# A change to a kernel

A Trainium2 kernel in raw Bass. Each change is traced through the code before it is run; then its result is given, and at the end why.

## The inputs

The reference program's inputs, by name, type and shape:

~~~text
x: float32 [6250, 128]
src: int32 [100000]
dst: int32 [100000]
edge_type_200: int32 [100000]
L0_gnn_W_l: float32 [128, 128]
L0_gnn_b_l: float32 [128]
L0_gnn_W_r: float32 [128, 128]
L0_gnn_b_r: float32 [128]
L0_gnn_att: float32 [4, 32]
L0_gnn_bias: float32 [128]
L0_gnn_gamma: float32 [128]
L0_gnn_beta: float32 [128]
L1_gnn_kernel: float32 [128, 128]
L1_gnn_kernel_attention: float32 [256, 1]
L2_gnn_query_kernel: float32 [128, 128]
L2_gnn_query_bias: float32 [128]
L2_gnn_key_kernel: float32 [128, 128]
L2_gnn_key_bias: float32 [128]
L2_gnn_kernel: float32 [128, 128]
L2_gnn_bias: float32 [128]
L3_gnn_rel_emb: float32 [200, 128]
L3_gnn_Wn: float32 [2, 128, 128]
L3_gnn_Wl: float32 [2, 128, 128]
L3_gnn_Wa: float32 [2, 128, 128]
~~~

## The kernel

This version passes the check below. Parts that the changes do not touch are left out, as marked.

~~~python
from contextlib import ExitStack
import itertools
import numpy as np
import concourse.bass as bass
from concourse import mybir
F32 = mybir.dt.float32
F16 = mybir.dt.float16
BF16 = mybir.dt.bfloat16
I16 = mybir.dt.int16
I32 = mybir.dt.int32
ALU = mybir.AluOpType
ACT = mybir.ActivationFunctionType
AX = mybir.AxisListType
P = 128
N, E, D = 6250, 100000, 128
NT = -(-N // P)
NP = NT * P
NW = NP + P
G = 4
RING = 8
T = -(-(E + NP) // (P * G * RING)) * G * RING
# ... lines 22 to 29 left out
TB = T // 8
NBLK = T // TB
# ... lines 32 to 36 left out
CB = 7
BATCHES = NT // CB
# ... lines 39 to 44 left out
class Kit:
    def __init__(self, nc, stack):
        self.nc, self.stack, self.sems = nc, stack, []
    def sb(self, name, shape, dt=F32):
        return self.stack.enter_context(self.nc.sbuf_tensor(name, shape, dt))
    def ps(self, name, shape, dt=F32):
        size = int(np.prod(shape[1:]))
# ... lines 52 to 56 left out
    def sem(self, name):
        if not self.sems:
            self.stack.callback(self.nc.all_engine_barrier)
            self.stack.callback(self.clear)
        sem = self.stack.enter_context(self.nc.semaphore(name))
        self.sems.append(sem.num)
        return sem
# ... lines 64 to 69 left out
def wait_count(eng, sem, value):
    if value > 0:
        eng.wait_ge(sem, value)
def constants(nc, c):
    with ExitStack() as st:
        kit = Kit(nc, st)
        cst_done, cst_int, cst_cast = kit.sem("cst_done"), kit.sem("cst_int"), kit.sem("cst_cast")
# ... lines 77 to 80 left out
        def _(pool):
# ... lines 82 to 85 left out
            pool.iota(tiles[:], pattern=[[TB * P, NBLK]], base=0, channel_multiplier=P).then_inc(cst_int, 1)
# ... lines 87 to 100 left out
def sort_edges(nc, c, w, src, dst, etype, lo_rows, sorted_dst, runs, etype_at):
    KEYS = (DST, SRC)
    with ExitStack() as st:
        kit = Kit(nc, st)
        ent = kit.sb("ent", [P, 3, T], I32)
        part = kit.sb("part", [P, 2, T], I32)
# ... lines 107 to 158 left out
        (filled, loaded, prep, made, turned, turn_copied, rows_out, onehot, counted, off, prefixed, begun, self_off,
         self_oh, self_mm, flag_ps, flagged, unflagged, derived_ps, derived, real_ps, started, run_out, pads_done,
         same_ps, same_done, perm_oh, perm_mm, back_in, back_ps, back_copied, code_done) = (
            kit.sem(f"sort_{n}") for n in
# ... lines 163 to 166 left out
        row_in = [kit.sem(f"sort_row_in{b}") for b in range(4)]
        (turned_lo, hot, hist_done, prefix_done, sum_done, carry_hi_done, carry_done, base_done,
         pick_done, place_done, lo_ps, lo_done) = (
            [kit.sem(f"sort_{n}{k}") for k in (SRC, DST)] for n in
            ("turned_lo", "hot", "hist_done", "prefix_done", "sum_done", "carry_hi_done", "carry_done",
             "base_done", "pick_done", "place_done", "lo_ps", "lo_done"))
        mult_done, split_done, shaped = kit.sem("sort_mult_done"), kit.sem("sort_split_done"), kit.sem("sort_shaped")
        zeroed = kit.sem("sort_zeroed")
        w_cleared, w_loaded, w_turned, w_copied, w_split, w_pieces_in = (
            kit.sem(f"w_{n}") for n in ("cleared", "loaded", "turned", "copied", "split", "pieces_in"))
        rel_zero = kit.sem("w_rel_zero")
        stepped, steps_in, steps_out, rises_done, above_done = (
            kit.sem(f"sort_{n}") for n in ("stepped", "steps_in", "steps_out", "rises_done", "above_done"))
# ... lines 180 to 220 left out
        def _(sp):
# ... lines 222 to 245 left out
            for table, width in pads:
                sp.dma_start(table[NP:NW, :], zero_rows[:, 0:width]).then_inc(w_loaded, 16)
# ... lines 248 to 261 left out
            for r in range(4):
                sp.wait_ge(sent[r], c.pool_count[r])
# ... lines 264 to 467 left out
        def _(dve):
# ... lines 469 to 472 left out
            dve.tensor_single_scalar(part[:], ent[:, 0:2], P - 1, ALU.bitwise_and).then_inc(made, 1)
            dve.wait_ge(made, 1)
            dve.tensor_copy(low[:], part[:]).then_inc(made, 1)
            dve.wait_ge(made, 2)
            dve.tensor_scalar(above[:], low[:], -1.0, 0.5, ALU.mult, ALU.add).then_inc(above_done, 1)
            dve.tensor_single_scalar(part[:], ent[:, 0:2], 7, ALU.arith_shift_right).then_inc(made, 1)
            dve.wait_ge(made, 3)
            dve.tensor_copy(high[:], part[:]).then_inc(made, 1)
# ... lines 481 to 484 left out
            dve.tensor_copy(code[:], code_i[:].bitcast(F16)).then_inc(made, 1)
            dve.wait_ge(made, 8)
            dve.wait_ge(prep, 1 + 5)
            def high_hots(k, s, b, sem):
                n, at = len(blocks(s)), col(s, 0)
                dve.tensor_tensor(hi[:, b, 0:n], replicate(high[:, k, at:at + n], 2, NT),
                                  replicate(wide[:, 0:NT], 1, n), ALU.is_equal).then_inc(sem, 1)
# ... lines 492 to 508 left out
            for i, k in enumerate(KEYS):
# ... lines 510 to 512 left out
            for i, k in enumerate(KEYS):
# ... lines 514 to 552 left out
            for i, k in enumerate(KEYS):
# ... lines 554 to 600 left out
            def permuted(s, part):
                for g in blocks(s):
                    if g // 4 != part:
# ... lines 604 to 688 left out
            dve.tensor_copy(etype_at[:], cols[:, 1])
        @block.gpsimd
        def _(pool):
# ... lines 692 to 718 left out
            for i in range(NT):
                pool.indirect_dma_start(sorted_dst, bass.IndirectOffsetOnAxis(ap=begin_i[:, DST, i:i + 1], axis=0),
                                        pay[:, i, :], None).then_inc(self_sent, 16)
            for s in range(US):
                pool.wait_ge(place_done[DST], s + 1)
                for g in blocks(s):
                    pool.indirect_dma_start(
                        sorted_dst, bass.IndirectOffsetOnAxis(ap=place_i[:, 4 * DST + s % 4, g:g + 1], axis=0),
                        pay[:, col(s, g), :], None).then_inc(sent[s % 4], 16)
def load_step(nc, c, x, slot_rows, tab0):
    with ExitStack() as st:
        kit = Kit(nc, st)
# ... lines 731 to 736 left out
        last_f = kit.sb("last_f", [TB, 2, NBLK])
        last_row = kit.sb("last_row_f", [TB, 2, NBLK])
        srow = kit.sb("slot_row", [TB, 2, NBLK, P], F16)
# ... lines 740 to 747 left out
        ps_last = kit.ps("load_ps_last", [TB, 2, 2, NBLK])
        ps_row = kit.ps("load_ps_row", [TB, G, P])
        x_in = [kit.sem(f"load_x_in{j}") for j in range(BATCHES)]
        (x_zero, turned, xt_done, prod, tab_done, ends, ends_ps, wide_done, wide_in, run_done, slot_ps, placed,
         last_ps, last_done, row_ps, row_done, rows_out, degree, root) = (
            kit.sem(f"load_{n}") for n in
            ("x_zero", "turned", "xt_done", "prod", "tab_done", "ends", "ends_ps", "wide_done", "wide_in", "run_done",
             "slot_ps", "placed", "last_ps", "last_done", "row_ps", "row_done", "rows_out", "degree", "root"))
        bias_ps, bias_done = kit.sem("load_bias_ps"), kit.sem("load_bias_done")
        stored = [kit.sem(f"load_stored{b}") for b in range(2)]
# ... lines 758 to 760 left out
        def _(sp):
            for j in range(BATCHES):
# ... lines 763 to 766 left out
            sp.dma_start(c.x[0:rest, full], x[N - rest:N, :]).then_inc(x_in[BATCHES - 1], 16)
# ... lines 768 to 772 left out
            for j in range(BATCHES):
                sp.wait_ge(tab_done, (j + 1) * CB)
                for table, c0 in ((tab0, 0), (c.win0, D)):
                    sp.dma_start(table[j * CB * P:(j + 1) * CB * P, :].rearrange("(i p) d -> p i d", p=P),
                                 tab[:, j % 2, :, c0:c0 + D]).then_inc(stored[j % 2], 16)
            for b in range(2):
                sp.wait_ge(stored[b], 32 * ((BATCHES + 1 - b) // 2))
            sp.wait_ge(rows_out, 32)
        @block.tensor
        def _(pe):
# ... lines 783 to 794 left out
            for j in range(BATCHES):
                pe.wait_ge(x_in[j], 32 if j == BATCHES - 1 else 16)
                for s, (i0, i1) in enumerate(((0, G), (G, CB))):
# ... lines 798 to 801 left out
                for s, (i0, i1) in enumerate(((0, G), (G, CB))):
# ... lines 803 to 814 left out
            for k in (SRC, DST):
                for b in range(NBLK):
# ... lines 817 to 823 left out
        def _(act):
# ... lines 825 to 828 left out
            for j in range(BATCHES):
                for s, n in enumerate((G, CB - G)):
# ... lines 831 to 834 left out
        def _(dve):
            def evict(j):
                wait_count(dve, stored[j % 2], 32 * (j // 2))
# ... lines 838 to 875 left out
            for j in range(4, BATCHES):
# ... lines 877 to 879 left out
            dve.tensor_tensor(last_row[:], ps_last[:, 1], replicate(c.row_of[:], 1, 2), ALU.add)\
# ... lines 881 to 883 left out
            dve.tensor_copy(c.last_row[:], last_row[:]).then_inc(last_done, 1)
def gather_rows(pool, k, table, index, rows, used, landed):
    q = k % RING
    wait_count(pool, used, k - RING + 1)
    for g in range(G):
# ... lines 889 to 894 stand in the diff
        skip_runtime_bounds_check_because="a tile's first node is a rank among the NP nodes")[1]
def part_table(c, width):
    return c.parts[0:POS * width].rearrange("(r w) -> r w", w=width)
def part_rows(c, width, k):
    return part_table(c, width)[k * G * P:(k + 1) * G * P, :].rearrange("(g p) w -> p g w", p=P)
def carry_masks(dve, c, key, made):
    for b in range(NBLK):
        dve.tensor_single_scalar(c.carry[:, b, b * TB:], c.first_bc[key][0:TB, b * TB:], c.last_node[:, key, b:b + 1],
                                 ALU.is_equal).then_inc(made, 1)
    for b in range(NBLK):
        own = c.carry[:, b, b * TB:(b + 1) * TB]
        dve.wait_ge(made, b + 1)
        dve.tensor_tensor(own, own, c.before[0:TB, 0:TB], ALU.mult).then_inc(made, 1)
def carry_bounds(dve, c, key, last, same, made):
    first, end_slot = c.first_bc[key][0:8, :], c.last_slot[key][0:8, :]
# ... lines 910 to 921 left out
OB = 4
def attention_pass(nc, c, name, key, heads, dot, table, window_table, runs, slot_rows):
    width = D // heads
# ... lines 925 to 928 left out
    index, slot, first = c.neighbour[key], c.slot[key], c.first[key]
    engine = mybir.EngineType
    with ExitStack() as st:
        kit = Kit(nc, st)
        rows = kit.sb(f"{name}_rows", [P, RING, G, rw])
        win = kit.sb(f"{name}_win", [P, WB, G, D])
        row = kit.sb(f"{name}_row", [P, RB, G * P], F16)
# ... lines 936 to 942 left out
        top = kit.sb(f"{name}_top", [hg, 2, P])
# ... lines 944 to 946 left out
        sums = kit.sb(f"{name}_sums", [P, OB, G, w])
# ... lines 948 to 953 left out
        (sel_t_done, z_done, relu_done, leaky_done, prod_done, score_done, score_ps, prefix_done, top_done, diff_done, exp_done,
         weight_ps, weight_done, val_done, sums_ps, sums_done, masks, bounds) = (
            kit.sem(f"{name}_{n}") for n in
# ... lines 957 to 959 left out
        landed, landed_before = c.pool_dma, list(c.pool_count)
        win_in = [kit.sem(f"{name}_win_in{i}") for i in range(WB)]
        row_in, run_in = ([kit.sem(f"{name}_{n}{i}") for i in range(RB)] for n in ("row_in", "run_in"))
        stored = [kit.sem(f"{name}_stored{i}") for i in range(OB)]
# ... lines 964 to 966 left out
        def _(sp):
            for k in range(GROUPS):
# ... lines 969 to 971 left out
                for g in range(G):
                    sp.dma_start(win[:, b, g, :], window_table[bass.ds(starts[g], P), :]).then_inc(win_in[b], 16)
                wait_count(sp, top_done, k - RB + 1)
                sp.dma_start(run[:, m], replicate(runs[k * G:k * G + G], 1, heads)).then_inc(run_in[m], 16)
            for i in range(OB):
                sp.wait_ge(stored[i], 16 * (GROUPS // OB))
        @block.gpsimd
# ... lines 979 to 984 stand in the diff
                if 0 <= k - 2 < GROUPS:
                    j = k - 2
# ... lines 987 to 995 left out
                if k < GROUPS:
# ... lines 997 to 1000 left out
                    if not dot:
                        pe.wait_ge(landed[q], landed_before[q] + 16 * G * (k // RING + 1))
# ... lines 1003 to 1016 left out
        def _(act):
            def fetch_row(k):
                at = slice(k * G * P, (k + 1) * G * P)
                wait_count(act, sel_t_done, k - RB + 1)
                act.dma_start(row[:, k % RB], slot_rows[key:key + 1, at].to_broadcast([P, G * P]))\
# ... lines 1022 to 1024 left out
            for k in range(GROUPS + 5):
                if k + RB - 2 < GROUPS:
                    fetch_row(k + RB - 2)
                if 0 <= k - 5 < GROUPS:
                    j = k - 5
                    act.wait_ge(sums_done, j + 1)
                    act.dma_start(part_rows(c, w, j), sums[:, j % OB]).then_inc(stored[j % OB], 16)
# ... lines 1032 to 1041 left out
                if 0 <= k - 4 < GROUPS:
                    j = k - 4
                    act.wait_ge(sums_ps, j + 1)
                    wait_count(act, stored[j % OB], 16 * (j // OB))
                    act.activation(sums[:, j % OB].rearrange("p (i g) w -> p i (g w)", i=2),
# ... lines 1047 to 1053 left out
        def _(dve):
            carry_bounds(dve, c, key, last, same, bounds)
            if not dot:
                carry_masks(dve, c, key, masks)
            for k in range(-1, GROUPS + 4):
# ... lines 1059 to 1070 left out
                if 0 <= k - 1 < GROUPS:
                    j = k - 1
                    if dot:
                        dve.wait_ge(z_done, j + 1)
                        dve.wait_ge(landed[j % RING], landed_before[j % RING] + 16 * G * (j // RING + 1))
# ... lines 1076 to 1102 left out
                if 0 <= k - 3 < GROUPS:
                    j = k - 3
                    dve.wait_ge(weight_done, j + 1)
                    dve.tensor_tensor(val[:, j % 2, :, 0:D].rearrange("p g (h d) -> p g h d", h=heads),
                                      rows[:, j % RING, :, v0:].rearrange("p g (h d) -> p g h d", h=heads),
                                      replicate(val[:, j % 2, :, D:w], 3, width), ALU.mult).then_inc(val_done, 1)
# ... lines 1109 to 1113 left out
                                      AX.X, ALU.add).then_inc(score_done, 1)
                if 0 <= k - 2 < GROUPS:
# ... lines 1116 to 1121 stand in the diff
    engine = mybir.EngineType
    with ExitStack() as st:
        kit = Kit(nc, st)
        rows = kit.sb("l1_rows", [P, RING, G, w])
        win = kit.sb("l1_win", [P, WB, G, 4])
        row = kit.sb("l1_row", [P, RB, G * P], F16)
# ... lines 1128 to 1131 left out
        sums = kit.sb("l1_sums", [P, OB, G, w])
        ps_x = [kit.ps(f"l1_ps_x{i}", [P, G, 4]) for i in range(2)]
        ps_o = [kit.ps(f"l1_ps_o{i}", [P, 2, 512]) for i in range(2)]
        (sel_t_done, spread_done, add_done, leaky_done, e_done, exp_done, sel_done, sums_ps, sums_done, masks) = (
            kit.sem(f"l1_{n}") for n in
            ("sel_t_done", "spread_done", "add_done", "leaky_done", "e_done", "exp_done", "sel_done", "sums_ps",
             "sums_done", "masks"))
        landed, landed_before = c.pool_dma, list(c.pool_count)
        win_in = [kit.sem(f"l1_win_in{i}") for i in range(WB)]
        row_in = [kit.sem(f"l1_row_in{i}") for i in range(RB)]
        stored = [kit.sem(f"l1_stored{i}") for i in range(OB)]
        block = st.enter_context(nc.Block())
        @block.sync
        def _(sp):
            for k in range(GROUPS):
# ... lines 1147 to 1149 left out
                for g in range(G):
                    sp.dma_start(win[:, b, g, :], window_table[bass.ds(starts[g], P), :]).then_inc(win_in[b], 16)
            for i in range(OB):
                sp.wait_ge(stored[i], 16 * (GROUPS // OB))
        @block.gpsimd
# ... lines 1155 to 1160 stand in the diff
                if k < GROUPS:
                    b = k % WB
# ... lines 1163 to 1177 left out
        def _(act):
            def fetch_row(k):
                at = slice(k * G * P, (k + 1) * G * P)
                wait_count(act, sel_t_done, k - RB + 1)
                act.dma_start(row[:, k % RB], slot_rows[key:key + 1, at].to_broadcast([P, G * P]))\
# ... lines 1183 to 1185 left out
            for k in range(GROUPS + 4):
                if k + RB - 2 < GROUPS:
                    fetch_row(k + RB - 2)
                if 0 <= k - 4 < GROUPS:
                    j = k - 4
                    act.wait_ge(sums_done, j + 1)
                    act.dma_start(part_rows(c, w, j), sums[:, j % OB]).then_inc(stored[j % OB], 16)
                if 0 <= k - 3 < GROUPS:
                    j = k - 3
                    act.wait_ge(sums_ps, j + 1)
                    wait_count(act, stored[j % OB], 16 * (j // OB))
                    act.activation(sums[:, j % OB].rearrange("p (i g) w -> p i (g w)", i=2),
# ... lines 1198 to 1204 left out
        def _(dve):
            carry_masks(dve, c, key, masks)
            for k in range(-1, GROUPS + 2):
# ... lines 1208 to 1213 left out
                if 0 <= k - 1 < GROUPS:
                    j = k - 1
                    dve.wait_ge(spread_done, j + 1)
                    dve.wait_ge(landed[j % RING], landed_before[j % RING] + 16 * G * (j // RING + 1))
# ... lines 1218 to 1237 left out
                if 0 <= k - 1 < GROUPS:
                    j = k - 1
                    dve.wait_ge(leaky_done, j + 1)
# ... lines 1241 to 1246 stand in the diff
    index, real_slot = c.neighbour[key], c.real_slot[key]
    with ExitStack() as st:
        kit = Kit(nc, st)
        rows = kit.sb(f"{name}_rows", [P, RING, G, D])
        sel = kit.sb(f"{name}_sel", [P, 2, G, P])
        sums = kit.sb(f"{name}_sums", [P, OB, G, w])
# ... lines 1253 to 1259 stand in the diff
        landed, landed_before = c.pool_dma, list(c.pool_count)
        stored = [kit.sem(f"{name}_stored{i}") for i in range(OB)]
        block = st.enter_context(nc.Block())
        @block.sync
        def _(sp):
            for j in range(GROUPS):
                sp.wait_ge(sums_done, j + 1)
                sp.dma_start(part_rows(c, w, j), sums[:, j % OB]).then_inc(stored[j % OB], 16)
            for i in range(OB):
                sp.wait_ge(stored[i], 16 * (GROUPS // OB))
        @block.gpsimd
# ... lines 1271 to 1276 stand in the diff
                pe.wait_ge(sel_done, k + 1)
                wait_count(pe, sums_done, k - 1)
                if types is not None:
                    for g in range(G):
                        pe.matmul(ps_c[k % 2][:, g], sel16[:, k % 2, g], kind[:, k % 2, g], start=True, stop=True)
                pe.wait_ge(landed[k % RING], landed_before[k % RING] + 16 * G * (k // RING + 1))
# ... lines 1283 to 1286 left out
        def _(act):
            for k in range(GROUPS):
                act.wait_ge(sums_ps, k + 1)
                wait_count(act, stored[k % OB], 16 * (k // OB))
                if types is not None:
                    act.activation(sums[:, k % OB].bitcast(F16)[:, :, 2 * D:4 * D], ps_c[k % 2], ACT.Copy)
                act.activation(sums[:, k % OB, :, 0:D], ps_o[k % 2], ACT.Copy).then_inc(sums_done, 1)
        @block.vector
        def _(dve):
            if types is not None:
                carry_masks(dve, c, key, masks)
                for b in range(NBLK):
                    dve.wait_ge(masks, NBLK + b + 1)
                    dve.tensor_copy(c.carry16[:, b, b * TB:], c.carry[:, b, b * TB:])
            for k in range(GROUPS):
                wait_count(dve, sums_ps, k - 1)
                for g in range(G):
                    at = k * G + g
                    if types is not None:
                        dve.tensor_single_scalar(kind[:, k % 2, g], c.iota16[:], types[:, at:at + 1], ALU.is_equal)
                        dve.tensor_single_scalar(sel16[:, k % 2, g], c.iota16[:, 0:P], real_slot[:, at:at + 1],
                                                 ALU.is_equal)
                    ins = dve.tensor_single_scalar(sel[:, k % 2, g], c.iota16[:, 0:P], real_slot[:, at:at + 1],
# ... lines 1310 to 1315 stand in the diff
    rel = stage in ("rel0", "rel1")
    norm = stage != "rel0"
    own = stage in ("dot", "rel0")
    tw = 0 if weight is None else D if own else D + 5 if stage == "gat" else weight.shape[-1]
    part = part_table(c, w)
    with ExitStack() as st:
        kit = Kit(nc, st)
        name = f"n_{stage}"
        hw = D if rel else w
        FB = 2 if stage == "rel0" else 3
# ... lines 1326 to 1332 stand in the diff
        if stage == "rel0":
            spare = c.by_src[:].rearrange("p a t -> p (a t)")
# ... lines 1335 to 1339 left out
        b_at = kit.sb(f"{name}_b", [P, 1 if stage == "rel0" else 2, cb, D]) if stage in ("gat", "rel0", "rel1") else None
        b = [b_at[:, 0], b_at[:, 0 if stage == "rel0" else 1]] if b_at is not None else None
# ... lines 1342 to 1344 left out
        std = kit.sb(f"{name}_std", [P, 2, 2, cb])
        shift = kit.sb(f"{name}_shift", [P, 2, cb])
# ... lines 1347 to 1353 stand in the diff
            back = kit.sb(f"{name}_back", [heads, T + 1])
            most = kit.sb(f"{name}_most", [heads, T])
            gap = kit.sb(f"{name}_gap", [heads, 2, T])
            factor = kit.sb(f"{name}_factor", [TB, 2, NBLK, heads])
# ... lines 1358 to 1361 left out
        ps_f = bank_a[0][0:TB, 0:2 * NBLK * heads].rearrange("t (i b h) -> t i b h", i=2, b=NBLK) if heads else None
# ... lines 1363 to 1366 left out
        ps_count = bank_a[3].bitcast(F16).rearrange("p (g t n) -> p g t n", g=G, t=2)
        n_po = 3 if stage == "rel0" else 4
        po = bank_a[0:n_po]
        (head_in, patched, patch_out, carry_ps, tops_ps, tops_done, edge, bound, gap_done, exp_done_t, factor_ps,
         factor_done, scaled, types_ps, types_done) = (
            kit.sem(f"{name}_{n}") for n in
            ("head_in", "patched", "patch_out", "carry_ps", "tops_ps", "tops_done", "edge", "bound", "gap_done",
             "tail_exp", "factor_ps", "factor_done", "scaled", "types_ps", "types_done"))
        (den_done, inv_done, ratio_done, shift_done, scaled_x, gamma_done, affine_done, below_done, exp_done,
         elu_done, sum_done, x_done, rrelu_done) = (
            kit.sem(f"{name}_{n}") for n in
            ("den_done", "inv_done", "ratio_done", "shift_done", "scaled_x", "gamma_done", "affine_done",
             "below_done", "exp_done", "elu_done", "sum_done", "x_done", "rrelu_done"))
        stats_done, moments_done, std_done, rstd_done = ([kit.sem(f"{name}_{n}{u}") for u in range(2)] for n in
                                                         ("stats_done", "moments_done", "std_done", "rstd_done"))
        (turned, xt_done, prod, tab_done, self_done, counts_ps, counts_done, agg_ps, agg_added, agg_done) = (
            kit.sem(f"{name}_{n}") for n in
            ("turned", "xt_done", "prod", "tab_done", "self_done", "counts_ps", "counts_done", "agg_ps", "agg_added",
             "agg_done"))
# ... lines 1386 to 1392 stand in the diff
        def pieces(j):
            return enumerate(((0, G), (G, size[j])))
        def batch(of, j):
# ... lines 1396 to 1405 stand in the diff
                if stage == "rel0":
                    wait_count(pool, counts_ps, 2 * (j - FB + 1))
                for i in range(size[j]):
                    n = begin[j] + i
                    pool.indirect_dma_start(fin[:, j % FB, i], None, part,
                                            bass.IndirectOffsetOnAxis(ap=c.node_row[:, key, n:n + 1], axis=0))\
                        .then_inc(landed[j], 16)
        @block.sync
        def _(sp):
            heads_of = part.rearrange("(b t p) w -> t b p w", t=TB, p=P)[:, :, 0, 0:hw]
# ... lines 1416 to 1418 left out
            for j in range(BATCHES):
                rows = slice(begin[j] * P, begin[j + 1] * P)
                if weight is not None:
                    sp.wait_ge(tab_done, begin[j + 1])
                    for table, c0, c1 in outputs:
                        sp.dma_start(table[rows, :].rearrange("(i p) d -> p i d", p=P), tab[:, j % 2, 0:size[j], c0:c1])\
                          .then_inc(stored[j % 2], 16)
                else:
                    sp.wait_ge(x_done, j + 1)
                    full, rest = min(size[j], N // P - begin[j]), N % P
                    sp.dma_start(out[begin[j] * P:(begin[j] + full) * P, :].rearrange("(i p) d -> p i d", p=P),
                                 c.own[:, begin[j]:begin[j] + full]).then_inc(stored[0], 16)
                    if full < size[j]:
                        sp.dma_start(out[N - rest:N, :], c.own[0:rest, begin[j] + full]).then_inc(stored[0], 16)
            if weight is not None:
                for i in range(2):
                    sp.wait_ge(stored[i], 16 * len(outputs) * ((BATCHES + 1 - i) // 2))
            else:
                sp.wait_ge(stored[0], 16 * (BATCHES + 1))
        @block.tensor
        def _(pe):
            if heads:
# ... lines 1441 to 1445 left out
                for i in range(2):
                    for t in range(NBLK):
                        mm = pe.transpose(ps_f[:, i, t], gap[:, i, t * TB:(t + 1) * TB], c.ident[0:heads, 0:heads])
# ... lines 1449 to 1456 stand in the diff
                    for h, (c0, c1) in enumerate(((0, 512), (512, T))):
                        for i in range(NBLK):
# ... lines 1459 to 1465 left out
            for i in range(NBLK):
                cols = slice(i % 2 * (w if not rel else D), (i % 2 + 1) * (w if not rel else D))
                for k in range(i + 1):
                    mm = pe.matmul(ps_carry[:, i // 2, cols], c.carry[:, k, i * TB:(i + 1) * TB],
                                   last_in[:, k, 0:D] if rel else last_in[:, k], start=k == 0,
                                   stop=k == i and not rel)
                if rel:
                    if stage == "rel0":
                        pe.wait_ge(types_done, 4)
                    for t in range(2):
                        mm = pe.matmul(ps_carry[:, i // 2, cols], c.types_carry[:, t, i * TB:(i + 1) * TB],
# ... lines 1477 to 1483 stand in the diff
                    for i in range(i0, i1):
                        of = fin[:, j % FB, i].bitcast(F16)
# ... lines 1486 to 1490 left out
                    for i in range(i0, i1):
                        n = begin[j] + i
                        wait_count(pe, agg_done, n - 1)
                        for t in range(2):
                            mm = pe.matmul(ps_agg[n % 2], count_t[:, i - i0, t],
                                           c.rel_w[:, t].rearrange("r l d -> r (l d)"), start=t == 0, stop=t == 1)
                        mm.then_inc(agg_ps, 1)
            def products(j):
                pe.wait_ge(x_done, j + 1)
                of = a[:, j % 2] if stage == "rel0" else c.x[:, begin[j]:begin[j + 1]]
# ... lines 1501 to 1514 left out
            for t in range(BATCHES + 1):
                if stage == "rel0" and t < BATCHES:
# ... lines 1517 to 1520 left out
        def _(act):
# ... lines 1522 to 1530 left out
            if stage == "rel0":
                for t in range(2):
                    for h, (c0, c1) in enumerate(((0, 512), (512, T))):
# ... lines 1534 to 1536 left out
            def by_type(j):
                for s, (i0, i1) in pieces(j):
# ... lines 1539 to 1541 left out
                    act.activation(count_t[:, 0:i1 - i0], ps_count[:, 0:i1 - i0], ACT.Copy).then_inc(counts_done, 1)
                    for i in range(i0, i1):
                        n = begin[j] + i
                        act.wait_ge(agg_added, n + 1)
                        act.activation(c.rel1[:, n], ps_agg[n % 2][:, D:2 * D], ACT.Copy).then_inc(agg_done, 1)
            def products(j):
                for s, (i0, i1) in pieces(j):
                    act.wait_ge(turned, 2 * j + s + 1)
                    wait_count(act, prod, begin[j] - (size[j - 1] - G) * (1 - s) if j else 0)
                    act.activation(xt[:, s, 0:i1 - i0], px[s][:, 0:i1 - i0], ACT.Copy).then_inc(xt_done, 1)
                wait_count(act, stored[j % 2], 16 * len(outputs) * (j // 2))
                if stage == "gat" and j == 0:
                    act.wait_ge(filled, 1)
                for i in range(size[j]):
# ... lines 1556 to 1572 left out
            def deviation(j, u):
                act.wait_ge(moments_done[u], j + 1)
                act.activation(batch(std[:, u], j), moments[:, u, j % 2, 0:size[j], 1], ACT.Sqrt, bias=c.eps[:])\
                   .then_inc(std_done[u], 1)
            def center(j):
                act.wait_ge(shift_done, j + 1)
                for i in range(size[j]):
# ... lines 1580 to 1582 left out
            def exponent(j):
                act.wait_ge(affine_done, j + 1)
                act.activation(batch(a, j), b[j % 2][:, 0:size[j]], ACT.Relu, scale=-1.0).then_inc(below_done, 1)
                act.wait_ge(below_done, j + 1)
                act.activation(batch(a, j), batch(a, j), ACT.Exp, scale=-1.0).then_inc(exp_done, 1)
            for t in range(BATCHES + 2):
                here, late, later = (0 <= t - lag < BATCHES for lag in range(3))
                if stage == "gat":
# ... lines 1591 to 1599 left out
                elif stage == "rel0":
# ... lines 1601 to 1604 left out
                elif stage == "rel1":
# ... lines 1606 to 1613 left out
        def _(dve):
            if stage == "gat":
                dve.memset(tab[:], 1.0).then_inc(filled, 1)
            if heads:
# ... lines 1618 to 1635 left out
                                       ALU.add, ALU.max).then_inc(bound, 1)
                dve.wait_ge(bound, 5)
# ... lines 1638 to 1645 stand in the diff
                    parts_of = rows[:, :, 0:D].rearrange("t b (h d) -> t b h d", h=heads)
                    dve.tensor_tensor(parts_of, parts_of, replicate(factor[:, i], 3, D // heads), ALU.mult)\
# ... lines 1648 to 1651 left out
            for i in range(NBLK // 2):
                dve.wait_ge(carry_ps, 2 * i + 2)
                to = head[:, 2 * i:2 * i + 2]
# ... lines 1655 to 1661 stand in the diff
                    dve.bn_stats(stats[:, u, i], a[:, j % 2, i]).then_inc(stats_done[u], 1)
                dve.wait_ge(stats_done[u], begin[j + 1])
                for i in range(size[j]):
# ... lines 1665 to 1670 left out
            def normalise(j):
                inverse(j, 1)
                for i in range(size[j]):
                    n = begin[j] + i
                    to = c.own[:, n] if stage == "rel1" else c.x[:, n]
# ... lines 1676 to 1690 left out
            def first_half(j):
                of = arrived(j)
                if stage == "gat":
# ... lines 1694 to 1696 left out
                elif stage == "edge":
                    inverse_den(j, of[:, :, D + 2:D + 3], 1e-9)
                    for i in range(size[j]):
# ... lines 1700 to 1704 left out
                elif stage == "dot":
# ... lines 1706 to 1711 left out
                elif stage == "rel0":
                    wait_count(dve, x_done, j)
                    wait_count(dve, turned, 2 * (j - 1))
                    for i in range(size[j]):
# ... lines 1716 to 1724 left out
                else:
                    wait_count(dve, x_done, j - 1)
                    dve.tensor_tensor(batch(a, j), of, c.rel1[:, begin[j]:begin[j + 1]], ALU.add).then_inc(ratio_done, 1)
                    dve.wait_ge(ratio_done, j + 1)
                    scaled_sum(j, a[:, j % 2])
            def scaled_sum(j, to):
                for i in range(size[j]):
# ... lines 1732 to 1735 left out
            def elu_and_residual(j):
                dve.wait_ge(below_done, j + 1)
                dve.scalar_tensor_tensor(b[j % 2][:, 0:size[j]], b[j % 2][:, 0:size[j]], 0.0, batch_x(j), ALU.max, ALU.add).then_inc(elu_done, 1)
                dve.wait_ge(exp_done, j + 1)
                dve.wait_ge(elu_done, j + 1)
                dve.scalar_tensor_tensor(batch(a, j), batch(a, j), -1.0, b[j % 2][:, 0:size[j]], ALU.add, ALU.add)\
# ... lines 1742 to 1744 left out
            def shifts(j):
                inverse(j, 0)
                dve.scalar_tensor_tensor(batch(shift, j), moments[:, 0, j % 2, 0:size[j], 0], -1.0, batch(std[:, 0], j),
                                         ALU.mult, ALU.mult).then_inc(shift_done, 1)
            def affine(j):
                dve.wait_ge(scaled_x, j + 1)
                dve.tensor_tensor(b[j % 2][:, 0:size[j]], b[j % 2][:, 0:size[j]],
                                  replicate(c.gamma[:], 1, size[j]), ALU.mult).then_inc(gamma_done, 1)
                dve.wait_ge(gamma_done, j + 1)
                dve.tensor_tensor(b[j % 2][:, 0:size[j]], b[j % 2][:, 0:size[j]],
                                  replicate(c.beta[:], 1, size[j]), ALU.add).then_inc(affine_done, 1)
            def residual(j):
                dve.wait_ge(sum_done, j + 1)
                dve.scalar_tensor_tensor(b[j % 2][:, 0:size[j]], batch(a, j), RRELU, batch(a, j), ALU.mult, ALU.max)\
                   .then_inc(rrelu_done, 1)
                dve.wait_ge(rrelu_done, j + 1)
                dve.tensor_tensor(batch(a, j), b[j % 2][:, 0:size[j]], batch_x(j), ALU.add).then_inc(elu_done, 1)
                dve.wait_ge(elu_done, j + 1)
                statistics(j, 1)
            def own_rows(j):
                for i in range(size[j]):
# ... lines 1766 to 1769 left out
            for t in range(BATCHES + 2):
                here, late, later = (0 <= t - lag < BATCHES for lag in range(3))
                if here:
                    first_half(t)
                if stage == "gat":
# ... lines 1775 to 1782 left out
                elif stage == "rel0":
                    if late:
                        own_rows(t - 1)
                elif stage == "rel1":
# ... lines 1787 to 1789 left out
                        normalise(t - 1)
                else:
                    if late:
# ... lines 1793 to 1799 stand in the diff
    c = Memory()
    dram = lambda name, shape, dt=F32: nc.dram_tensor(name, shape, dt, kind="Internal").ap()
    sorted_dst = dram("sorted_dst", (POS, 2))
    lo_rows, slot_rows = dram("lo_rows", (2, POS), F16), dram("slot_rows", (2, POS), F16)
    runs = [dram(f"runs{k}", (T, 2 * P)) for k in (SRC, DST)]
    tab0, tab1, tab2 = dram("tab0", (NP, D)), dram("tab1", (NP, D + 4)), dram("tab2", (NP, 2 * D))
    tab3, tab4 = dram("tab3", (NP, D)), dram("tab4", (NP, D))
    c.win0, c.win1, c.win2 = dram("win0", (NW, D)), dram("win1", (NW, 4)), dram("win2", (NW, D))
    c.parts = dram("parts", (POS * 2 * D,))
    with ExitStack() as st:
# ... lines 1810 to 1815 stand in the diff
        c.iota16, c.row_of = kit.sb("iota16", [P, 2 * P], F16), kit.sb("row_of", [TB, NBLK])
        c.lane, c.lane_int = kit.sb("lane", [P, 1]), kit.sb("lane_int", [P, 1], I32)
        c.w0, c.w1, c.w2 = kit.sb("w0", [P, 2 * D]), kit.sb("w1", [P, D + 2]), kit.sb("w2", [P, 3 * D])
# ... lines 1819 to 1823 left out
        etype_at = kit.sb("etype_at", [P, T])
# ... lines 1825 to 1829 left out
        c.last_slot = [kit.sb(f"last_slot{k}", [P, T], F16) for k in (SRC, DST)]
        constants(nc, c)
        sort_edges(nc, c, weights, src, dst, etype, lo_rows, sorted_dst, runs, etype_at)
        x_at = kit.sb("x_at", [P, NT, D])
        c.x = x_at[:]
        c.carry, c.bounds = kit.sb("carry_mask", [TB, NBLK, T]), kit.sb("bounds", [P, 2, T])
        c.last_node, c.last_row = kit.sb("last_node", [TB, 2, NBLK]), kit.sb("last_row", [TB, 2, NBLK], I32)
# ... lines 1837 to 1842 stand in the diff
        edge_score_pass(nc, c, tab1, c.win1, slot_rows)
        node_step(nc, c, "edge", SRC, D + 4, c.w2[:], c.bias_rows[:, 2 * D:], [(0, D), (2 * D, 3 * D)],
                  [(tab2, 0, 2 * D), (c.win2, 2 * D, 3 * D)])
        attention_pass(nc, c, "l2", SRC, 8, True, tab2, c.win2, runs[SRC], slot_rows)
        own = kit.sb("own", [P, NT, D])
# ... lines 1848 to 1857 stand in the diff
        "L0_gnn_bias", "L0_gnn_gamma", "L0_gnn_beta", "L1_gnn_kernel", "L1_gnn_kernel_attention",
        "L2_gnn_query_kernel", "L2_gnn_query_bias", "L2_gnn_key_kernel", "L2_gnn_key_bias", "L2_gnn_kernel",
        "L2_gnn_bias", "L3_gnn_rel_emb", "L3_gnn_Wn", "L3_gnn_Wl", "L3_gnn_Wa"]
def kernel(**inputs):
# ... lines 1862 to 1865 left out
    for name in _INS:
        a = np.ascontiguousarray(inputs[name])
        arrays[f"in_{name}_dram"] = a
        aps[name] = nc.dram_tensor(f"in_{name}_dram", a.shape, mybir.dt.from_np(a.dtype), kind="ExternalInput").ap()
    out = nc.dram_tensor("out_0_dram", (N, D), F32, kind="ExternalOutput").ap()
# ... lines 1871 to 1873 left out
~~~

## The check

Each version is built for the chip and then run in the instruction-level simulator with its race detector on. The run must end, and the outputs must be finite and agree with the reference within bounds. A version can fail by a data race, a semaphore race, a deadlock, NaN or inf, wrong values, a read of memory that it has not written, or a refusal by the build. The simulator fills memory that was never written with NaN and refuses most reads of bytes that still belong to an earlier tile. The race detector takes semaphore waits and drains, with what follows from them, as order. Queue order serves between TensorE's matmuls and transposes, except in the row-tile case below; on another engine it does not order a compute instruction's write after an earlier compute instruction's read, whatever the distance. It also counts as data races, when nothing orders them, two engines on one PSUM bank and 32-partition quadrant, reads included; two matmuls from different row tiles of one tiling mode into one bank and quadrant; and two Pool instructions in which different Q7 cores both read or both write the same 16 partitions, the cores being counted from each operand's start partition. A wait on an engine's compute instruction covers its earlier compute instructions. Most reads of SBUF or PSUM bytes last written under another tensor's name are refused, padding included.

## Change 1, to the kernel above

~~~diff
--- before.py
+++ after.py
@@ -889,6 +889,14 @@
         pool.indirect_dma_start(rows[:, q, g, :], None, table,
                                 bass.IndirectOffsetOnAxis(ap=index[:, k * G + g:k * G + g + 1], axis=0))\
             .then_inc(landed[q], 16)
+def gather_last(pool, c, key, width, stored):
+    for i in range(NBLK - 1):
+        groups = (i + 1) * TB // G
+        for b in range(OB):
+            pool.wait_ge(stored[b], 16 * len(range(b, groups, OB)))
+        pool.indirect_dma_start(c.last_rows[0:TB, i, 0:width], None, part_table(c, width)[0:(i + 1) * TB * P],
+                                bass.IndirectOffsetOnAxis(ap=c.last_row[:, key, i:i + 1], axis=0))\
+            .then_inc(c.early, 16)
 def window_starts(nc, engine, first, k):
     return nc.values_load_multi_w_load_instructions(
         first[0:1, k * G:k * G + G], engines=[engine], min_val=0, max_val=NP - 1,
@@ -979,6 +987,7 @@
         def _(pool):
             for k in range(GROUPS):
                 gather_rows(pool, k, table, index, rows, val_done, landed)
+            gather_last(pool, c, key, w, stored)
         @block.tensor
         def _(pe):
             for k in range(GROUPS + 4):
@@ -1116,6 +1125,7 @@
                     j = k - 2
                     dve.tensor_copy(c.edge_top[0:hg, j], top[:, j % 2, 0::P - 1])
         c.pool_count = [n + 16 * T // RING for n in landed_before]
+        c.early_count += 16 * (NBLK - 1)
 def edge_score_pass(nc, c, table, window_table, slot_rows):
     key, name, w = SRC, "l1", D + 4
     index, real_slot, first = c.neighbour[key], c.real_slot[key], c.first[key]
@@ -1155,6 +1165,7 @@
         def _(pool):
             for k in range(GROUPS):
                 gather_rows(pool, k, table, index, rows, sums_ps, landed)
+            gather_last(pool, c, key, w, stored)
         @block.tensor
         def _(pe):
             for k in range(GROUPS + 3):
@@ -1241,6 +1252,7 @@
                     wait_count(dve, exp_done, j - 1)
                     dve.tensor_scalar(e[:, j % 2, 2], e[:, j % 2, 1], -2.0, 2.0, ALU.max, ALU.min).then_inc(e_done, 1)
         c.pool_count = [n + 16 * T // RING for n in landed_before]
+        c.early_count += 16 * (NBLK - 1)
 def sum_pass(nc, c, name, table, types=None):
     key = DST
     w = D if types is None else 2 * D
@@ -1253,7 +1265,8 @@
         ps_o = [kit.ps(f"{name}_ps_o{i}", [P, G, D]) for i in range(2)]
         if types is not None:
             sel16 = kit.sb(f"{name}_sel16", [P, 2, G, P], F16)
-            kind = kit.sb(f"{name}_kind", [P, 2, G, 2 * P], F16)
+            kind = c.spare_rows.rearrange("p b d -> p (b d)")[:, 0:2 * G * P].bitcast(F16)\
+                .rearrange("p (j g n) -> p j g n", j=2, g=G)
             ps_c = [kit.ps(f"{name}_ps_c{i}", [P, G, 2 * P]) for i in range(2)]
         sel_done, sums_ps, sums_done, masks = (kit.sem(f"{name}_{n}") for n in
                                                ("sel_done", "sums_ps", "sums_done", "masks"))
@@ -1271,6 +1284,7 @@
         def _(pool):
             for k in range(GROUPS):
                 gather_rows(pool, k, table, index, rows, sums_ps, landed)
+            gather_last(pool, c, key, w, stored)
         @block.tensor
         def _(pe):
             for k in range(GROUPS):
@@ -1310,6 +1324,7 @@
                                                    ALU.is_equal)
                 ins.then_inc(sel_done, 1)
         c.pool_count = [n + 16 * T // RING for n in landed_before]
+        c.early_count += 16 * (NBLK - 1)
 def node_step(nc, c, stage, key, w, weight=None, bias=None, relu=(), outputs=(), out=None):
     heads = {"gat": 4, "dot": 8}.get(stage, 0)
     layer = 1 if stage == "rel1" else 0
@@ -1326,7 +1341,7 @@
         size = (CB,) * BATCHES if stage == "rel0" else (8, 8, 8, 7, 7, 6, 5)
         begin = [0, *itertools.accumulate(size)]
         cb = max(size)
-        last_at = kit.sb(f"{name}_last", [P, NBLK, w])
+        last_at = c.last_rows[:, :, 0:w]
         last_in = last_at[0:TB]
         head = kit.sb(f"{name}_head", [TB, NBLK, hw])
         fin = kit.sb(f"{name}_fin", [P, FB, cb, w])
@@ -1347,7 +1362,7 @@
         if weight is not None:
             tab = kit.sb(f"{name}_tab", [P, 2, cb, tw])
             self_l = kit.sb(f"{name}_self_l", [P, 2, D]) if own else None
-        count_t = last_at[:, 0:G].rearrange("p g (t n) -> p g t n", t=2) if stage == "rel0" else None
+        count_t = kit.sb(f"{name}_count_t", [P, G, 2, P]) if stage == "rel0" else None
         if heads:
             tops = kit.sb(f"{name}_tops", [heads, 2, GROUPS, G])
             run = kit.sb(f"{name}_run", [heads, T + 1])
@@ -1386,7 +1401,6 @@
         stored = [kit.sem(f"{name}_stored{i}") for i in range(2)]
         filled = kit.sem(f"{name}_filled")
         landed, before = c.pool_dma, list(c.pool_count)
-        fin_before = [n + 16 for n in before]
         block = st.enter_context(nc.Block())
         read_done = {"gat": ratio_done, "edge": sum_done, "dot": ratio_done, "rel0": agg_added, "rel1": ratio_done}[stage]
         per_batch = CB if stage == "rel0" else 1
@@ -1396,10 +1410,10 @@
             return of[:, j % 2, 0:size[j]]
         @block.gpsimd
         def _(pool):
-            for i in range(NBLK):
-                pool.indirect_dma_start(last_in[:, i], None, part,
-                                        bass.IndirectOffsetOnAxis(ap=c.last_row[:, key, i:i + 1], axis=0))\
-                    .then_inc(landed[i], 16)
+            i = NBLK - 1
+            pool.indirect_dma_start(last_in[:, i], None, part,
+                                    bass.IndirectOffsetOnAxis(ap=c.last_row[:, key, i:i + 1], axis=0))\
+                .then_inc(landed[i], 16)
             pool.wait_ge(patch_out, 16)
             for j in range(BATCHES):
                 wait_count(pool, read_done, (j - FB + 1) * per_batch)
@@ -1449,8 +1463,8 @@
                 mm.then_inc(factor_ps, 1)
                 pe.wait_ge(scaled, 4)
             else:
-                for i in range(NBLK):
-                    pe.wait_ge(landed[i], before[i] + 16)
+                pe.wait_ge(c.early, c.early_count)
+                pe.wait_ge(landed[NBLK - 1], before[NBLK - 1] + 16)
             if stage == "rel0":
                 counts = last_in.bitcast(F16)
                 for t in range(2):
@@ -1477,7 +1491,7 @@
                                        c.rel_w[:, t, layer], start=False, stop=t == 1)
                 mm.then_inc(carry_ps, 1)
             def by_type(j):
-                pe.wait_ge(landed[j], fin_before[j] + 16 * size[j])
+                pe.wait_ge(landed[j], before[j] + 16 * size[j])
                 for s, (i0, i1) in pieces(j):
                     m = 2 * j + s
                     wait_count(pe, counts_done, m)
@@ -1638,8 +1652,8 @@
                 dve.tensor_tensor(gap[:, 0], back[:, 1:T + 1], low, ALU.max).then_inc(bound, 1)
                 dve.wait_ge(bound, 6)
                 dve.tensor_tensor(gap[:, 0], low, gap[:, 0], ALU.subtract).then_inc(gap_done, 1)
-                for i in range(NBLK):
-                    dve.wait_ge(landed[i], before[i] + 16)
+                dve.wait_ge(c.early, c.early_count)
+                dve.wait_ge(landed[NBLK - 1], before[NBLK - 1] + 16)
                 dve.wait_ge(head_in, 16)
                 dve.wait_ge(factor_done, 1)
                 for i, rows in enumerate((last_in, head)):
@@ -1655,7 +1669,7 @@
                 dve.tensor_tensor(to, to, ps_carry[:, i].rearrange("t (b w) -> t b w", b=2), ALU.add)\
                    .then_inc(patched, 1)
             def arrived(j):
-                dve.wait_ge(landed[j], fin_before[j] + 16 * size[j])
+                dve.wait_ge(landed[j], before[j] + 16 * size[j])
                 return fin[:, j % FB, 0:size[j]]
             def statistics(j, u):
                 for i in range(size[j]):
@@ -1793,7 +1807,7 @@
                         normalise(t - 1)
                     if stage == "dot" and later:
                         own_rows(t - 2)
-        c.pool_count = [n + 16 + (16 * size[i] if i < BATCHES else 0) for i, n in enumerate(before)]
+        c.pool_count = [n + 16 * (size[i] if i < BATCHES else 1) for i, n in enumerate(before)]
 def build(nc, x, src, dst, etype, weights, out):
     class Memory:
         pass
@@ -1810,6 +1824,7 @@
         kit = Kit(nc, st)
         c.pool_dma = [kit.sem(f"pool_dma{i}") for i in range(RING)]
         c.pool_count = [0] * RING
+        c.early, c.early_count = kit.sem("early_last"), 0
         c.ident, c.ones, c.before = kit.sb("ident", [P, P]), kit.sb("ones", [P, P]), kit.sb("before", [P, P])
         c.ident16, c.one16 = kit.sb("ident16", [P, P], F16), kit.sb("one16", [1, P], F16)
         c.one_row, c.eps = kit.sb("one_row", [1, P]), kit.sb("eps", [P, 1])
@@ -1837,6 +1852,8 @@
         c.node_row = kit.sb("node_row", [P, 2, NT], I32)
         c.inv, c.has_in, c.no_in = (kit.sb(n, [P, NT]) for n in ("inv", "has_in", "no_in"))
         c.edge_top = kit.sb("edge_top", [G * 8, GROUPS, 2])
+        last_rows = kit.sb("last_rows", [P, NBLK, D + 8])
+        c.last_rows = last_rows[:]
         load_step(nc, c, x, slot_rows, tab0)
         attention_pass(nc, c, "l0", DST, 4, False, tab0, c.win0, runs[DST], slot_rows)
         node_step(nc, c, "gat", DST, D + 4, c.w1[:], outputs=[(tab1, 0, D + 4), (c.win1, D + 1, D + 5)])
@@ -1848,10 +1865,13 @@
         c.own = own[:]
         node_step(nc, c, "dot", SRC, D + 8, c.w3[:, 0], outputs=[(tab3, 0, D)])
         c.carry16 = by_src[0:TB].rearrange("p a t -> p (a t)").bitcast(F16).rearrange("p (b t) -> p b t", b=NBLK)
-        sum_pass(nc, c, "l3a", tab3, types=etype_at)
         rel1 = kit.sb("rel1", [P, NT, D])
         c.rel1, c.types_carry = rel1[:], c.bounds[:]
+        c.spare_rows = last_rows[:]
+        c.last_rows = c.rel1[:, NT - 2 * NBLK:].rearrange("p (b j) d -> p b (j d)", j=2)
+        sum_pass(nc, c, "l3a", tab3, types=etype_at)
         node_step(nc, c, "rel0", DST, 2 * D, c.w3[:, 1], outputs=[(tab4, 0, D)])
+        c.last_rows = last_rows[:]
         sum_pass(nc, c, "l3b", tab4)
         node_step(nc, c, "rel1", DST, D, out=out)
 _INS = ["x", "src", "dst", "edge_type_200", "L0_gnn_W_l", "L0_gnn_b_l", "L0_gnn_W_r", "L0_gnn_b_r", "L0_gnn_att",
~~~

### Trace

1. The diff, hunk by hunk.
- New `gather_last`: waits on `stored[b]`, 7 indirect DMAs from `parts` into `c.last_rows[0:TB, i, 0:width]`, each +16 on `c.early`.
- Called at the Pool tail of `attention_pass`, `edge_score_pass` and `sum_pass`; each adds 112 to `early_count`.
- `kind` becomes an F16 view of `c.spare_rows`.
- `node_step`: `last_at` is a view of `c.last_rows`; `count_t` is its own tile; `fin_before` goes; only block 7 is gathered there, on `landed[7]`; waits and `pool_count` follow.
- `build`: semaphore `early_last`, tile `last_rows`, `rel1` allocated earlier, `c.last_rows` switched around l3a and rel0.

2. Numbers. NT = 49, NP = 6272, T = 26·32 = 832, TB = 104, NBLK = 8. The passes run T/G = 208 groups, OB = 4. BATCHES = 7.

3. Does `gather_last` wait for all the rows it can read? For i = 0, `groups` = 26; the waits are 16·7 on `stored[0]` and `stored[1]` (groups 0..24 and 1..25), 16·6 on the other two. Groups 0..25 write tiles 0..103, rows 0..13311, and the source slice is `[0:104*128]`, exactly those. i = 3: 104 groups, 26 per semaphore, rows below 53248. i = 6: 182 groups, counts 46, 46, 45, 45. The index is `row_of` (i·TB·P + t·P) plus a slot, inside block i. The slice starts at 0, so absolute rows stay correct.

4. Could another DMA's increments meet an intermediate wait on `stored[b]`? The Trainium skill's DMA page warns that two DMAs in flight on one semaphore can fill the count early. ScalarE does `wait_count(act, stored[j % OB], 16 * (j // OB))` before writing sums j, and the store of j follows `sums_done` j+1. So store j+4 is issued only after store j has given its full 16. The same pair stands in `edge_score_pass` and `sum_pass`. One store per semaphore is in flight, and a wait at a multiple of 16 names a definite set.

5. Can Pool block the pass? `gather_last` follows all 208 `gather_rows` calls; no `wait_ge` in the pass names `c.early`. Final values are 52·16 = 832 per semaphore, above the last wait of 736. No cycle.

6. Are seven DMAs in flight on `c.early` sound? Its only waits are at `c.early_count`: 112 for gat, then 224, 336, 448, 560 for rel1. Each equals everything ever issued, so no partial count is trusted. The addition sits in the pass; `node_step` never alters it, so tracing time does not matter. The semaphore belongs to the outer kit, and a pass kit clears only its own.

7. No `wait_ge` in the pass names `c.early`; suppose the gathers outlive their pass. What do they touch then? Destination `c.last_rows` is a tile in the outer stack. Source `parts` is next written by the patch in `node_step`, at slot 0 of tiles, which a last row may share. That write follows `patched`, after `carry_ps`, after PE's waits on `c.early` and `landed[7]` (edge, rel0, rel1), or after `scaled` 4, behind DVE's same two waits (gat, dot). This closes the DRAM write-after-read.

8. `landed` accounting. Batches j = 0..6 put 16·size[j] on `landed[j]`; block 7's gather puts 16 on `landed[7]`. Waits are `before[j] + 16*size[j]` and `before[7] + 16`. New `pool_count`: i < 7 gives 16·size[i], i = 7 gives 16. All agree, for size 7 everywhere and for (8,8,8,7,7,6,5). The removed block gathers' waits are replaced by the `c.early` wait in both branches.

9. Widths and keys. l0 DST 132 feeds gat 132; l1 SRC 132 feeds edge; l2 SRC 136 feeds dot; l3a DST 256 feeds rel0; l3b DST 128 feeds rel1. `last_rows` holds 136 columns. With w = 132 the view has row step 136; `last_in[:, k]` and `rows[:, :, 0:D]` split d only, which a strided view allows. The remaining factor lines are left out.

10. l3a destination. `c.rel1[:, 33:]` is 16 rows of 128, regrouped to [P, 8, 256]: w = 256 fits exactly. Writer and reader share the name `rel1`. Block 7 is gathered into the same view in rel0. The F16 bitcast has an even contiguous last dim.

11. Does rel0 overwrite `last_in` early? ScalarE writes `c.rel1[:, n]`, n = 33 first in batch 4. Before it, `act.wait_ge(agg_added, n + 1)`, whose DVE add needs `agg_ps` from a PE matmul issued after all carry matmuls and count reads of `last_in`. The skill's TensorE page says matmuls complete in program order. So the PE reads are finished. Stage rel1 later reads all 49 rows, each rewritten by rel0.

12. `kind` on `spare_rows`: 8·136 = 1088 fp32, first 1024 give 2048 F16 = 2·4·256, the old shape. DVE writes it before PE's `sel_done` wait; `wait_count(dve, sums_ps, k - 1)` guards reuse. Its bytes were last used in "dot", with the kit barrier between; l3a's gathers go to `rel1`, so no DMA meets `kind`. l3b writes `last_rows` by DMA after rel0, and `c.last_rows` is switched back before that call. The name stays `last_rows` throughout.

13. `count_t` was [P, 4, 2, 128] by view and is now that shape as a tile. The ScalarE write and PE reads keep their waits; one hazard with `last_in` disappears.

14. Does it fit? `last_rows` adds 8·136·4 = 4352 bytes from load_step on. gat and edge lose 4224, so +128; dot 0; rel1 +256; rel0 loses 8192 and gains 4096 + 4352, so +256. l3a gains 25088 + 4352 − 4096 = 25344, but its printed local tiles are 16384 + 4096 + 16384 + 2048 = 38912. Rel0, which already held `rel1`, had 8192 + 4096 + 14336 + 3584 + 7168 + 1024 + 112 + 56 = 38568 in printed tiles, with others left out. So l3a probably lies near the old rel0 peak. The full total cannot be formed; load_step and the attention passes grow by 4352, and that is the residual risk.

15. Operands: the new indirect DMAs come from GpSimd, SBUF and DRAM only, 104 partitions with one int32 index each, as the block-7 gather has. `c.last_row` is written in load_step before any pass. Legal.

16. Weighing. The riskiest new access is the gather from `parts` while later groups are still being stored; the four `stored[b]` waits with the sliced source close it. Second is the overlay on `rel1`, closed by `agg_added`. No fault has been found on any schedule; only unseen space remains. The forecast is that the version passes.

Verdict before the run: it passes the check (chance of passing: 86 in 100).

### Result

The version passed the check. It also gave the right result on a Trainium2 chip.

## Why change 1 passed

A near version was refused by the build:

~~~text
AssertionError: ran out of SBUF while allocating tensor l3a_kind (dt.float16[128, 2, 4, 256]); need 4096B, have 2880B (base=226464, top=229344)
  line 1889, in kernel: build(nc, aps["x"], aps["src"], aps["dst"], aps["edge_type_200"], aps, out)
  line 1870, in build: sum_pass(nc, c, "l3a", tab3, types=etype_at)
  line 1268, in sum_pass: kind = kit.sb(f"{name}_kind", [P, 2, G, 2 * P], F16)
  line 49, in sb: return self.stack.enter_context(self.nc.sbuf_tensor(name, shape, dt))
~~~

From that version to this one:

~~~diff
--- before.py
+++ after.py
@@ -895,5 +895,5 @@
         for b in range(OB):
             pool.wait_ge(stored[b], 16 * len(range(b, groups, OB)))
-        pool.indirect_dma_start(c.last_rows[0:TB, i, 0:width], None, part_table(c, width),
+        pool.indirect_dma_start(c.last_rows[0:TB, i, 0:width], None, part_table(c, width)[0:(i + 1) * TB * P],
                                 bass.IndirectOffsetOnAxis(ap=c.last_row[:, key, i:i + 1], axis=0))\
             .then_inc(c.early, 16)
@@ -1266,5 +1266,6 @@
         if types is not None:
             sel16 = kit.sb(f"{name}_sel16", [P, 2, G, P], F16)
-            kind = kit.sb(f"{name}_kind", [P, 2, G, 2 * P], F16)
+            kind = c.spare_rows.rearrange("p b d -> p (b d)")[:, 0:2 * G * P].bitcast(F16)\
+                .rearrange("p (j g n) -> p j g n", j=2, g=G)
             ps_c = [kit.ps(f"{name}_ps_c{i}", [P, G, 2 * P]) for i in range(2)]
         sel_done, sums_ps, sums_done, masks = (kit.sem(f"{name}_{n}") for n in
@@ -1867,4 +1868,5 @@
         rel1 = kit.sb("rel1", [P, NT, D])
         c.rel1, c.types_carry = rel1[:], c.bounds[:]
+        c.spare_rows = last_rows[:]
         c.last_rows = c.rel1[:, NT - 2 * NBLK:].rearrange("p (b j) d -> p b (j d)", j=2)
         sum_pass(nc, c, "l3a", tab3, types=etype_at)
~~~

The easiest place to break was SBUF space in `sum_pass` "l3a". `rel1`, 49·128·4 = 25088 bytes per partition, is now allocated before that pass, and `last_rows`, 8·136·4 = 4352 bytes, is live too. The near version still gave `kind` its own tile of 2·4·256·2 = 4096 bytes. The message reports 229344 − 226464 = 2880 left, so it was 1216 short.

Here `kind` is a view of `c.spare_rows`, whose 1088 fp32 columns cover the 1024 needed. `kind` is the last SBUF tile of the pass, so nothing printed after it asks for the 2880. The overlay is safe because `c.last_rows` points at `rel1` during l3a, so the tail gathers do not land on `kind`. It returns to `last_rows[:]` before l3b.

The rule that decides is the allocator's limit, from the message.

The early reads of `parts` are held by the `stored[b]` waits: the first 26 groups need counts 7, 7, 6, 6. The slice `[0:(i + 1) * TB * P]` ends at exactly those rows. The `c.early` waits at full totals cover the landings. The near build stopped first, so its unsliced source was not run.

The trace in hindsight. The forecast was right. Step 3 decided it for ordering: the counts 7, 7, 6, 6 at i = 0 and 46, 46, 45, 45 at i = 6 recount correctly, and the source slice ends at the same groups. Step 12 closed the `kind` overlay. Step 14 summed l3a's printed tiles correctly to 38912 but settled the fit by a guess, "probably lies near the old rel0 peak". The message now gives 2880 bytes free once `kind` needs no tile. Step 6 rested on the left-out `clear`, and step 11 on the left-out DVE add. The pass settles the doubt over space, and the chip run gave the right result.

To carry over. When a change moves a large tile's allocation ahead of a pass, total that pass's SBUF peak as well. Where a scratch tile is laid over another, check that its bytes suffice and that no asynchronous DMA targets them during the pass.
